# A change to a kernel

A Trainium2 kernel in raw Bass. Each change is traced through the code before it is run; then its result is given, and at the end why.

## The inputs

From the reference program:

~~~python
kernel_name = 'mk_decoder_preln_d4_seqx_r8_040d6f'
~~~

The reference program's inputs, by name, type and shape:

~~~text
x: float32 [8, 128, 128]
ctx_1024: float32 [8, 128, 128]
mask_BxS2_bf1: bool [8, 128]
L0_attn_ln_w: float32 [128]
L0_attn_ln_b: float32 [128]
L0_attn_W_in: float32 [128, 512]
L0_attn_conv_w: float32 [256, 1, 4]
L0_attn_conv_b: float32 [256]
L0_attn_W_xproj: float32 [256, 136]
L0_attn_W_dt: float32 [8, 256]
L0_attn_b_dt: float32 [256]
L0_attn_A_log: float32 [256, 64]
L0_attn_D: float32 [256]
L0_attn_W_out: float32 [256, 128]
L0_xattn_W_q: float32 [128, 128]
L0_xattn_W_kv: float32 [128, 256]
L0_xattn_W_c: float32 [128, 128]
L0_ffn_gate_weight: float32 [8, 128]
L0_ffn_w_gate: float32 [8, 64, 128]
L0_ffn_w_up: float32 [8, 64, 128]
L0_ffn_w_down: float32 [8, 128, 64]
L0_ffn_ws_gate: float32 [128, 128]
L0_ffn_ws_up: float32 [128, 128]
L0_ffn_ws_down: float32 [128, 128]
L1_attn_qkv_w: float32 [384, 128]
L1_attn_qkv_b: float32 [384]
L1_attn_proj_w: float32 [128, 128]
L1_attn_proj_b: float32 [128]
L1_attn_rel_pos_emb: float32 [255, 128]
L1_xattn_W: float32 [128, 256]
L1_xattn_b: float32 [128]
L1_ffn_Wg: float32 [128, 16]
L1_ffn_bg: float32 [16]
L1_ffn_bias: float32 [16]
L1_ffn_W1: float32 [16, 128, 256]
L1_ffn_b1: float32 [16, 256]
L1_ffn_W2: float32 [16, 256, 128]
L1_ffn_b2: float32 [16, 128]
L2_attn_wq: float32 [128, 128]
L2_attn_wk: float32 [128, 32]
L2_attn_wv: float32 [128, 32]
L2_attn_wo: float32 [128, 128]
L2_xattn_w_sim: float32 [384]
L2_xattn_b_sim: float32 [1]
L2_xattn_W_qv: float32 [512, 128]
L2_xattn_b_qv: float32 [128]
L2_ffn_ln1_w: float32 [128]
L2_ffn_ln1_b: float32 [128]
L2_ffn_ln2_w: float32 [128]
L2_ffn_ln2_b: float32 [128]
L2_ffn_Wqkv: float32 [128, 384]
L2_ffn_bqkv: float32 [384]
L2_ffn_Wo: float32 [128, 128]
L2_ffn_bo: float32 [128]
L2_ffn_gate_W: float32 [128, 8]
L2_ffn_fc1_w: float32 [8, 512, 128]
L2_ffn_fc1_b: float32 [8, 512]
L2_ffn_fc2_w: float32 [8, 128, 512]
L2_ffn_fc2_b: float32 [8, 128]
L3_attn_W_attn: float32 [128, 256]
L3_attn_b_attn: float32 [256]
L3_attn_W_k2: float32 [128, 128]
L3_attn_b_k2: float32 [128]
L3_attn_W_proj: float32 [128, 128]
L3_attn_b_proj: float32 [128]
L3_xattn_Wq: float32 [128, 128]
L3_xattn_bq: float32 [128]
L3_xattn_Wk: float32 [128, 128]
L3_xattn_bk: float32 [128]
L3_xattn_Wv: float32 [128, 128]
L3_xattn_bv: float32 [128]
L3_xattn_Wo: float32 [128, 128]
L3_xattn_bo: float32 [128]
L3_ffn_shared_up: float32 [512, 128]
L3_ffn_shared_gate: float32 [512, 128]
L3_ffn_shared_down: float32 [128, 512]
L3_ffn_routed_up: float32 [7, 512, 128]
L3_ffn_routed_gate: float32 [7, 512, 128]
L3_ffn_routed_down: float32 [7, 128, 512]
L3_ffn_router_w: float32 [7, 128]
~~~

## The kernel

This version passes the check below. Parts that the changes do not touch are left out, as marked.

~~~python
from contextlib import ExitStack
import numpy as np
import concourse.bass as bass
from concourse import mybir
F32 = mybir.dt.float32
BF16 = mybir.dt.bfloat16
U8 = mybir.dt.uint8
U32 = mybir.dt.uint32
I32 = mybir.dt.int32
ACT = mybir.ActivationFunctionType
ALU = mybir.AluOpType
AX = mybir.AxisListType
B, S, D = 8, 128, 128
T = B * S
HALF = 512
H, DH = 16, 8
HG = 4
NG = H // HG
EPS = 1e-5
NEG = -1.0e30
BIG = float(2 ** 30)
INNER, STATE, RANK, TAPS = 256, 64, 8, 4
IC = INNER // 128
FREQ = S // 2 + 1
PAIRS, QUADS = 64, 16
ROW = D + 2
BLOCKS = {"L1f": 31, "L2f": 23, "L3f": 22}
class Steps:
    def __init__(self, sem):
        self.sem, self.n, self.i, self.k = sem, 0, None, 0
    def inc(self, instruction):
        instruction.then_inc(self.sem, 1)
        if self.i is None:
            self.n += 1
            return self.n
        self.k += 1
        return self.i * self.per + (self.n + self.k)
    def done(self, engine, instruction):
        engine.wait_ge(self.sem, self.inc(instruction))
# ... lines 40 to 45 left out
class Tally:
    def __init__(self, sem):
        self.sem, self.n, self.base = sem, 0, 0
# ... lines 49 to 53 left out
class Ring:
    def __init__(self, sem, depth, spare=0):
        self.sem, self.depth, self.spare = sem, depth, spare
        self.start = depth + spare
    def ended(self, n):
        return n + (self.start + 1)
    def free(self, n):
        return n + (self.spare + 1)
def layout(name_shapes):
    table, at = {}, 0
    for name, n in name_shapes:
        table[name] = (at, n)
# ... lines 66 to 84 left out
         ("dft", S), ("dft_swapped", S), ("corr_same", S), ("corr_swapped", S), ("roll_same", S), ("roll_swapped", S),
         ("L3f_router", 7)]
ROWS = [("L1a_bv", D), ("L1a_bo", D), ("L1x_b", D), ("L1f_bg", 16), ("L1f_bias", 16), ("L2x_b", D), ("L2x_bsim", 1),
        ("L2f_bv", D), ("L2f_bo", D), ("L3a_bo", D),
        ("L3x_bq", D), ("L3x_bk", D), ("L3x_bv", D), ("L3x_bo", D)]
# ... lines 90 to 95 stand in the diff
        self.n_norm = self.n_attn = self.n_tail = self.n_moe = self.n_route = 0
        def sb(name, shape, dt=F32):
            return ctx.enter_context(nc.sbuf_tensor(name, shape, dt))
        def sem(name):
            return ctx.enter_context(nc.semaphore(name))
        self.X = sb("X", [S, B, D])
        self.XN = sb("XN", [S, B, D])
# ... lines 103 to 105 left out
        self.O = sb("O", [S, B, D])
        self.mamba_pack = sb("mamba_pack", [128, MAMBA_N])
        self.small_pack = sb("small_pack", [128, SMALL_N])
        self.row_pack = sb("row_pack", [128, ROWS_N])
        self.neghalf, self.scratch = sb("neghalf", [S, B]), sb("scratch", [S, 1])
        self.identb = sb("identb", [128, 128], BF16)
        self.causalb, self.strictb = sb("causalb", [S, S], BF16), sb("strictb", [S, S], BF16)
        self.flipb = sb("flipb", [S, S], BF16)
        self.causal = lambda g, b: [(self.identb[:], bcast_mid(self.causalb[:], HG))]
        self.strict = lambda g, b: [(self.identb[:], bcast_mid(self.strictb[:], HG))]
        self.onesb, self.not_earlierb = sb("onesb", [S, S], BF16), sb("not_earlierb", [S, S], BF16)
        self.run_on = sb("run_on", [128, 17 * 16])
        self.slots_set = sem("slots_set")
        self.rel = sb("rel", [128, 2, D])
        self.pos_bias = sb("pos_bias", [S, H, S])
        self.mask8 = sb("mask8", [128, T], U8)
        self.masked_cos, self.masked_sin = sb("masked_cos", [D, B, S]), sb("masked_sin", [D, B, S])
        self.q_mask, self.k_mask = sb("q_mask", [128, T], BF16), sb("k_mask", [128, T], BF16)
        self.bias_loaded = sem("bias_loaded")
        self.ctx_mean = sb("ctx_mean", [D, B])
        self.loaded_x, self.loaded_mamba, self.loaded_rest = sem("loaded_x"), sem("loaded_mamba"), sem("loaded_rest")
        self.loaded_small = sem("loaded_small")
        self.stored = sem("stored")
        self.pe_steps, self.act_steps = Steps(sem("pe_steps")), Steps(sem("act_steps"))
        self.dve_steps, self.pool_steps = Steps(sem("dve_steps")), Steps(sem("pool_steps"))
        self.stats_ready, self.rstd_ready = sem("stats_ready"), sem("rstd_ready")
        self.normed, self.turned = sem("normed"), sem("turned")
# ... lines 133 to 136 left out
        self.proj, self.evac = sem("proj"), sem("evac")
        self.n_proj = self.n_evac = self.n_values = 0
# ... lines 139 to 150 left out
        self.sb, self.sem = sb, sem
# ... lines 152 to 159 left out
    def w(self, name, rows=slice(0, 128)):
        for table, pack in ((MAMBA_AT, self.mamba_pack), (SMALL_AT, self.small_pack)):
            if name in table:
                at, n = table[name]
                return pack[rows, at:at + n]
        raise KeyError(name)
    def row(self, name):
        at, n = ROWS_AT[name]
        return self.row_pack[:, at:at + n]
def bcast_mid(ap, n):
    return ap.unsqueeze(1).to_broadcast([ap.shape[0], n, ap.shape[1]])
# ... lines 171 to 173 left out
    for _ in range(times):
        nc.tensor.matmul(out, m.identb[:], bcast_mid(m.identb[:], HG), start=True, stop=True)
def start_stage(nc, m):
    d = m.dram
    with nc.Block() as block:
        @block.sync
        def _(sp):
            sp.dma_start(m.X[:], d["x"]).then_inc(m.loaded_x, 16)
            sp.dma_start(m.mamba_pack[:], d["mamba"]).then_inc(m.loaded_mamba, 16)
            sp.dma_start(m.row_pack[:], d["rows"].to_broadcast([128, ROWS_N])).then_inc(m.loaded_rest, 16)
            sp.dma_start(m.CT[:], d["ctx_feat"]).then_inc(m.loaded_rest, 16)
            sp.dma_start(m.CTOK[:], d["ctx_tok"]).then_inc(m.loaded_rest, 16)
            sp.dma_start(m.rel[:], d["rel_pos"]).then_inc(m.loaded_rest, 16)
            sp.dma_start(m.mask8[:], d["mask"].to_broadcast([128, T])).then_inc(m.loaded_rest, 16)
        @block.gpsimd
        def _(pool):
            nc.gpsimd.memset(m.neghalf[:], -0.5)
        @block.tensor
        def _(pe):
            for ring in m.rings["tensor"]:
                pe.sem_inc(ring.sem, ring.start)
        @block.scalar
        def _(act):
            for ring in m.rings["scalar"]:
                act.sem_inc(ring.sem, ring.start)
        @block.vector
        def _(dve):
# ... lines 201 to 203 left out
            m.dve_steps.done(dve, nc.vector.memset(m.k_mask[:], 0.0))
            nc.vector.memset(m.q_mask[32:33, :], 1.0)
            nc.vector.memset(m.k_mask[32:33, :], BIG)
            dve.wait_ge(m.loaded_x, 16)
            dve.wait_ge(m.loaded_mamba, 16)
            nc.vector.tensor_copy(m.identb[:], m.w("ident"))
def norm_stage(nc, m, src, dst, weight=None, bias=None):
    with ExitStack() as ctx:
# ... lines 212 to 218 stand in the diff
        self.stats = ctx.enter_context(nc.sbuf_tensor(f"stats{n}", [S, B, 6], F32))
# ... lines 220 to 226 stand in the diff
        HB = B // 2
        def copy_turned(engine, half):
            out, in_ = m.XNT[:, half * HALF:(half + 1) * HALF], ps[:, half * HALF:(half + 1) * HALF]
            if engine is nc.vector:
                if weight is None:
# ... lines 232 to 239 left out
        def _(dve):
            for half in range(2):
# ... lines 242 to 246 left out
                dve.wait_ge(m.dve_steps.sem, v)
                for b in batches:
                    v = m.dve_steps.inc(nc.vector.bn_aggr(mv[:, b, :], stats[:, b, :]))
                dve.wait_ge(m.dve_steps.sem, v)
                bs = slice(half * HB, (half + 1) * HB)
                nc.vector.tensor_scalar(ve[:, bs], mv[:, bs, 1], EPS, None, ALU.add).then_inc(m.stats_ready, 1)
# ... lines 253 to 257 left out
            dve.wait_ge(m.turned, 2 * n + 1)
            copy_turned(nc.vector, 0)
        @block.gpsimd
        def _(pool):
            for half in range(2):
                bs = slice(half * HB, (half + 1) * HB)
                pool.wait_ge(m.stats_ready, 2 * n + half + 1)
                nc.gpsimd.tensor_tensor(rstd[:, bs], ve[:, bs], m.neghalf[:, bs], ALU.pow).then_inc(m.rstd_ready, 1)
# ... lines 266 to 271 left out
                t = nc.tensor.transpose(ps[:, b * S:(b + 1) * S], dst[:, b, :], m.w("ident"))
# ... lines 273 to 277 left out
        def _(act):
            act.wait_ge(m.turned, 2 * n + 2)
            copy_turned(nc.scalar, 1)
def project(nc, m, jobs):
    with ExitStack() as ctx:
        ps = [ctx.enter_context(nc.psum_tensor(f"proj_ps{m.n_proj}_{i}", [128, HALF], F32)) for i in range(4)]
        block = ctx.enter_context(nc.Block())
# ... lines 285 to 290 left out
        def _(pe):
            for u, (j, half) in enumerate(units):
                weights, sources = jobs[j][1:3]
                if u >= 4:
                    pe.wait_ge(m.evac, base_e + u - 3)
                for i, (w, s) in enumerate(zip(weights, sources)):
                    t = nc.tensor.matmul(ps[u % 4][0:w.shape[1], :], w, s[:, cols(half)], start=(i == 0),
                                         stop=(i == len(weights) - 1))
                t.then_inc(m.proj, 1)
        @block.scalar
        def _(act):
            for u, (j, half) in enumerate(units):
                out, weights, sources, bias, func = (*jobs[j], None)[:5]
# ... lines 304 to 313 left out
def attention_inputs(nc, m, parts, v_source=None, v_weight=None, v_bias=None, turn=None, fresh=False):
    call = m.n_proj
    slots = 2 if turn else 4
    units = [(j, half) for j in range(len(parts)) for half in range(2)]
    with ExitStack() as ctx:
        ps = [[ctx.enter_context(nc.psum_tensor(f"in_ps{call}_{i}_{k}", [128, HALF], F32))
               for k in range(2 if turn else 1)] for i in range(slots)]
# ... lines 321 to 324 left out
        block = ctx.enter_context(nc.Block())
# ... lines 326 to 349 left out
        def copy_values(half, with_bias):
            bs = slice(4 * half, 4 * half + 4)
            out, in_ = m.V[:, bs, :, 0:DH], heads(pv[:, bs, :])
            if with_bias:
                bias = v_bias.rearrange("p (h d) -> p h d", h=H).unsqueeze(1).to_broadcast([S, B // 2, H, DH])
# ... lines 355 to 373 left out
        def _(pool):
            if fresh:
                nc.gpsimd.memset(m.V[:, :, :, DH:DH + 1], 1.0)
                nc.gpsimd.memset(m.V[:, :, :, DH + 1:], 0.0)
            if turn:
                for u, (j, half) in enumerate(units):
                    pool.wait_ge(m.evac, base_e + u + 1)
                    out = parts[j][0][:, cols(half)].rearrange("p (b s) -> p b s", b=B // 2)
                    nc.gpsimd.tensor_tensor(out, out, swapped[u][:], ALU.add)
        @block.scalar
        def _(act):
            if not turn:
                for u, (j, half) in enumerate(units):
                    out, bias = parts[j][0][:, cols(half)], parts[j][3]
# ... lines 388 to 393 left out
def attend(nc, m, QT, KT, O, bias, beside=None):
# ... lines 395 to 397 left out
    UNITS = B * NG
    with ExitStack() as ctx:
        sb = lambda name, shape, dt=F32: ctx.enter_context(nc.sbuf_tensor(f"{name}_a{call}", shape, dt))
        ps = lambda name, shape: ctx.enter_context(nc.psum_tensor(f"{name}{call}", shape, F32))
# ... lines 402 to 409 left out
        block = ctx.enter_context(nc.Block())
        ident = m.w("ident")
        @block.gpsimd
        def _(pool):
            for b in range(B):
                if beside is not None and b >= 2:
                    beside(pool, b - 2)
                if b >= 2:
                    pool.wait_ge(m.scored, U0 + (b - 1) * NG)
                nc.gpsimd.tensor_tensor(KH[b % 2][:], bcast_mid(KT[:, b * S:(b + 1) * S], HG),
                                        bcast_last(m.w("head_mask"), S), ALU.mult).then_inc(m.kh_ready, 1)
# ... lines 421 to 512 left out
        def _(act):
            def exp(u):
# ... lines 515 to 517 left out
                for j in range(HG):
                    t = nc.scalar.activation(shifted[u % 4][:, j, :], scores[u % 4][:, j, :], ACT.Exp, scale=-1.0,
                                             bias=nmax[:, u % 4, j:j + 1])
                t.then_inc(m.exped, 1)
            def evacuate(b):
# ... lines 523 to 525 left out
                nc.scalar.activation(POs[b % 2][:], PO[:], ACT.Copy).then_inc(m.po_copied, 1)
# ... lines 527 to 533 left out
def out_project(nc, m, O, weight, bias_row=None, bias_times=1.0, target=None, norm=None):
    Y = m.X if target is None else target
    n = m.n_tail
    m.n_tail += 1
    with ExitStack() as ctx:
        OT = ctx.enter_context(nc.sbuf_tensor(f"OT{n}", [D, T], F32))
        ps = ctx.enter_context(nc.psum_tensor(f"tail_t{n}", [D, T], F32))
        py = ctx.enter_context(nc.psum_tensor(f"tail_y{n}", [S, B, D], F32))
        norm = Norm(nc, m, ctx, *(norm or (m.X, m.XN)))
        block = ctx.enter_context(nc.Block())
# ... lines 544 to 548 left out
        def _(pe):
            for b in range(B):
                t = nc.tensor.transpose(ps[:, b * S:(b + 1) * S], O[:, b, :], m.w("ident"))
                if b % 4 == 3:
                    t.then_inc(m.proj, 1)
            for b in range(B):
# ... lines 555 to 557 left out
                if b % 4 == 3:
                    t.then_inc(m.proj, 1)
        @block.scalar
        def _(act):
            for half in range(2):
                act.wait_ge(m.proj, base_p + half + 1)
                nc.scalar.activation(OT[:, halves[half]], ps[:, halves[half]], ACT.Copy).then_inc(m.evac, 1)
        @block.vector
        def _(dve):
            if bias_row is not None:
                m.dve_steps.done(dve, nc.vector.scalar_tensor_tensor(
                    out=Y[:], in0=bcast_mid(bias_row, B), scalar=bias_times, in1=Y[:], op0=ALU.mult, op1=ALU.add))
        def add(dve, half):
            dve.wait_ge(m.proj, base_p + 3 + half)
            bs = slice(4 * half, 4 * half + 4)
# ... lines 573 to 634 stand in the diff
        norm = Norm(nc, m, ctx, m.X, m.XN)
        block = ctx.enter_context(nc.Block())
        base = m.n_proj
        m.n_proj += 2
        @block.tensor
        def _(pe):
            for b in range(B):
                for k, (source, w) in enumerate(terms):
                    t = nc.tensor.matmul(py[:, b, :], source(b), w, start=(k == 0), stop=(k == len(terms) - 1))
                if b % 4 == 3:
                    t.then_inc(m.proj, 1)
        @block.vector
        def _(dve):
            if bias_row is not None:
                m.dve_steps.done(dve, nc.vector.tensor_tensor(m.X[:], m.X[:], bcast_mid(bias_row, B), ALU.add))
        def add(dve, half):
            dve.wait_ge(m.proj, base + half + 1)
            bs = slice(4 * half, 4 * half + 4)
            return m.dve_steps.sem, m.dve_steps.inc(
                nc.vector.tensor_tensor(m.X[:, bs, :], m.X[:, bs, :], py[:, bs, :], ALU.add))
        norm.emit(block, add)
def mamba_stage(nc, m):
    norm_stage(nc, m, m.X, m.XN)
    norm_stage(nc, m, m.XN, m.O, m.w("ln_w"), m.w("ln_b"))
    with ExitStack() as outer:
        sb = lambda name, shape, dt=F32: outer.enter_context(nc.sbuf_tensor(name, shape, dt))
        u, gate, delta, du = (sb(name, [128, IC, T]) for name in ("u", "gate", "delta", "du"))
        A = sb("A", [128, IC, STATE])
        A_pairs = sb("A_pairs", [128, IC, QUADS, 2, STATE])
        D_order = sb("D_order", [128, IC, 128])
        B2, C2 = sb("B2", [128, T]), sb("C2", [128, T])
# ... lines 666 to 673 stand in the diff
        ps = lambda name, rows=128: ctx.enter_context(nc.psum_tensor(name, [rows, HALF], F32))
        padded = [sb(f"padded{c}", [128, B, S + TAPS - 1]) for c in range(IC)]
        conv = sb("conv", [128, IC, T])
        dt_low = sb("dt_low", [RANK, T])
        low, e, w, ln_w = (m.small_pack[:, k * IC * T:(k + 1) * IC * T].rearrange("p (c t) -> p c t", c=IC)
# ... lines 679 to 692 left out
        HB = B // 2
        halves = range(2)
        block = ctx.enter_context(nc.Block())
        @block.sync
        def _(sp):
            for h in halves:
                sp.wait_ge(du_ready, h + 1)
                for c in range(IC):
                    rows = m.dram["du_rows"][h * HB:(h + 1) * HB, c, :, :].rearrange("b r t -> r b t")
                    sp.dma_start(rows, du[:, c, cols[h]].rearrange("r (b t) -> r b t", b=HB)).then_inc(du_stored[h], 16)
        @block.tensor
        def _(pe):
            for ps, at, done, copied in ((Xp, 0, x_done, x_copied), (Gp, INNER, g_done, g_copied)):
                for h in halves:
                    for c in range(IC):
                        if h:
                            pe.wait_ge(copied, c + 1)
                        weight = W_in[:, at + c * 128:at + (c + 1) * 128]
                        nc.tensor.matmul(ps[c][:], weight, m.XNT[:, cols[h]], start=True, stop=True).then_inc(done, 1)
# ... lines 712 to 730 left out
        def _(act):
# ... lines 732 to 745 left out
            for h in halves:
# ... lines 747 to 754 left out
                for c in range(IC):
                    act.wait_ge(delta_done, h * IC + c + 1)
                    nc.scalar.activation(delta[:, c, cols[h]], Dp[c][:], ACT.Identity,
                                         bias=m.w("b_dt")[:, c:c + 1]).then_inc(delta_copied, 1)
# ... lines 759 to 765 left out
        def _(dve):
# ... lines 767 to 805 left out
            for h in halves:
# ... lines 807 to 810 left out
                nc.vector.tensor_tensor(at(du, h), at(delta, h), at(u, h), ALU.mult).then_inc(du_ready, 1)
        @block.gpsimd
        def _(pool):
            for c in range(IC):
                nc.gpsimd.memset(padded[c][:, :, 0:TAPS - 1], 0.0).then_inc(pads_ready, 1)
            nc.gpsimd.tensor_tensor(m.X[:], m.X[:], m.XN[:], ALU.add)
            nc.gpsimd.memset(Cz[:], 0.0)
            pool.wait_ge(a_ready, 1)
            for c in range(IC):
# ... lines 820 to 859 stand in the diff
    with ExitStack() as ctx:
        sb = lambda name, shape, dt=F32: ctx.enter_context(nc.sbuf_tensor(name, shape, dt))
        h = [m.small_pack[:, 0:S * PAIRS], sb("h1", [128, S * PAIRS])[:]]
        at_token = [a.rearrange("p (x t) -> p x t", t=S) for a in h]
        flat = lambda a: a.rearrange("p b d -> p (b d)")
        ring = [flat(m.XN[:]), m.XNT[:], flat(m.O[:]), flat(m.masked_cos[:]), flat(m.masked_sin[:]),
                flat(m.pos_bias[:, 0:H // 2, :]), flat(m.pos_bias[:, H // 2:, :])]
        R = len(ring)
        ring = [a.rearrange("p (s i t) -> p s i t", s=2, i=4) for a in ring]
# ... lines 869 to 880 stand in the diff
            rows = m.dram["du_rows"]
            for k in range(TILES):
                b, c, side, q = place(k)
                if k % (TILES // 2) == 0:
                    sp.wait_ge(du_stored[k // (TILES // 2)], 16 * IC)
                if k >= R:
                    sp.wait_ge(scanned, k - R + 1)
                first = ((b * IC + c) * 128 + 64 * side + 8 * q) * S
                for j in range(2):
# ... lines 890 to 897 stand in the diff
                b = place(k)[0]
# ... lines 899 to 904 stand in the diff
                if p >= 2:
                    pe.wait_ge(scanned, 2 * p - DEEP + 2)
                else:
                    pe.wait_ge(zeroed, DEEP)
                    if p == 1:
                        pe.wait_ge(scanned, 1)
# ... lines 911 to 921 left out
            def gather(n, part):
                b = n // IC
                if part == 0:
                    pe.wait_ge(scanned, (n + 1) * PER)
# ... lines 926 to 934 left out
                if part == 2:
                    t.then_inc(summed, 1)
            def fill(n, slot):
                if slot and n:
                    pe.wait_ge(y_copied, n)
                out = YT[:, 2:4, :] if slot else Y[:, 2:4, :, :]
                for _ in range(2 if slot else 8):
                    nc.tensor.matmul(out, m.identb[:], m.q_mask[:, 0:2 * S], start=True, stop=True)
            def turn_back(n):
                b, c = n // IC, n % IC
                pe.wait_ge(sum_copied, n + 1)
                if n >= 2:
                    pe.wait_ge(y_copied, n - 1)
                for j in range(2):
                    rows = slice(64 * j, 64 * j + 64)
                    for half in range(2):
                        at = slice(64 * half, 64 * half + 64)
                        nc.tensor.matmul(YT[rows, n % 2, at], D_order[:, c, rows],
                                         u[:, c, b * S + 64 * half:b * S + 64 * half + 64], start=True, stop=False)
# ... lines 954 to 968 stand in the diff
                if b:
                    act.wait_ge(summed, IC * b)
                for j in range(2):
                    rows = slice(64 * j, 64 * j + 64)
                    first = Cz[rows, 0, j:j + 1]
                    window = bass.AP(first.tensor, first.offset, [first.ap[0], [16 * 32, 8], [34, 16]])
                    t = nc.scalar.activation(window, C2[rows, b * S:(b + 1) * S].rearrange("p (i m) -> p i m", i=8),
                                             ACT.Copy)
                t.then_inc(c_placed, 1)
            def copy_sum(n):
                act.wait_ge(summed, n + 1)
                nc.scalar.activation(Ys[n % 2][:], Y[:, n % 2, :, :], ACT.Copy).then_inc(sum_copied, 1)
            def copy_y(n):
                b, c = n // IC, n % IC
                if n == 0:
                    for stored in du_stored:
                        act.wait_ge(stored, 16 * IC)
                act.wait_ge(sum_turned, n + 1)
                nc.scalar.activation(du[:, c, b * S:(b + 1) * S], YT[:, n % 2, :], ACT.Copy).then_inc(y_copied, 1)
            place_c(0)
            for k in range(TILES + 11):
                if k < TILES:
                    act.wait_ge(multiplied, k + 1)
                    x = decay[k % DEEP][:, :, :, 1:S].rearrange("p s i t -> p (s i) t")
                    nc.scalar.activation(x, x, ACT.Exp).then_inc(decayed, 1)
                if k >= 15 and k % 8 == 7 and (k - 15) // 8 < UNITS:
                    copy_sum((k - 15) // 8)
                if k % 16 == 7 and 0 < k // 16 < B:
# ... lines 997 to 1006 stand in the diff
                dve.wait_ge(decayed, k + 1)
                dve.wait_ge(fed, k + 1)
                if n >= 2 and k % PER == 0:
                    dve.wait_ge(summed, n - 1)
# ... lines 1011 to 1016 stand in the diff
        self.onehot = onehot
        self.n = n = m.n_route
        m.n_route += 1
        self.EP = EP = 16 if E > 8 else 8
        sb = lambda name, shape, dt=F32: ctx.enter_context(nc.sbuf_tensor(f"{name}_r{n}", shape, dt))
# ... lines 1022 to 1024 left out
        self.ps = ps if ps is not None else ctx.enter_context(nc.psum_tensor(f"logits{n}", [S, B, EP], F32))
    def emit(self, block):
        nc, m, n, E, EP, kind, comb = self.nc, self.m, self.n, self.E, self.EP, self.kind, self.comb
        val, eq, best, index, indexf = self.val, self.eq, self.best, self.index, self.indexf
        wt, tmp, ps = self.wt, self.tmp, self.ps
# ... lines 1030 to 1091 left out
        def _(pe):
            for b in range(B):
                t = nc.tensor.matmul(ps[:, b, 0:E], m.XNT[:, b * S:(b + 1) * S], self.weight, start=True, stop=True)
            t.then_inc(m.logits_done, 1)
# ... lines 1096 to 1107 left out
def sparse_stage(nc, m, layer, routed, FC, kind, func, weights, source, rows=(), b2=None, gated=False, last=False,
                 residual=None, affine=None):
    E, EP = routed, 16 if routed > 8 else 8
# ... lines 1111 to 1114 left out
    F = FC * 128
# ... lines 1116 to 1122 left out
    slots = m.dram[f"slots_{layer}"]
    results = m.dram["results"][0:2 * T + NB * 128, :]
    with ExitStack() as ctx:
        sb = lambda name, shape, dt=F32: ctx.enter_context(nc.sbuf_tensor(f"{name}_s{call}", shape, dt))
        bank = lambda name: ctx.enter_context(nc.psum_tensor(f"{name}_s{call}", [128, HALF], F32))
        sem = lambda name: m.tally(name)
        onehot = sb("onehot", [S, EP, 16], BF16)
        seen, place, count = sb("seen", [S, N]), sb("place", [S, EP, 16]), sb("count", [S, EP, 16])
        blocks, ends, first = sb("blocks", [S, EP]), sb("ends", [S, EP]), sb("first", [S, EP])
# ... lines 1132 to 1134 left out
        W = [space[:, i * WIDTH:(i + 1) * WIDTH] for space in dead for i in range(space.shape[1] // WIDTH)]
        W += [sb(f"W{i}", [128, WIDTH])[:] for i in range(2)]
        DEEP = len(W)
# ... lines 1138 to 1143 left out
        Y = [bank(f"Y{i}") for i in range(2)]
# ... lines 1145 to 1155 left out
        norm = None if last else Norm(nc, m, ctx, m.X, m.XN)
# ... lines 1157 to 1162 left out
        turned, turned_copied, up_done, acted, hid_ready = (
            sem(n) for n in ("turned", "turned_copied", "up_done", "acted", "hid_ready"))
# ... lines 1165 to 1173 left out
        block = ctx.enter_context(nc.Block())
# ... lines 1175 to 1177 left out
            def _(pool):
                nc.gpsimd.tensor_tensor(m.X[:], m.X[:], residual[:], ALU.add).then_inc(residual_added.sem, residual_added.by(1))
# ... lines 1180 to 1296 left out
                    t = nc.tensor.transpose(norm.ps[0:EP, b * S:(b + 1) * S], comb[:, b, :], m.w("ident"))
# ... lines 1298 to 1320 left out
        def _(act):
# ... lines 1322 to 1330 left out
            else:
# ... lines 1332 to 1335 left out
                for j in range(NB):
# ... lines 1337 to 1339 left out
                    for fc in range(FC):
                        t = nc.scalar.activation(hid[j % HIDS][:, fc, :], G[j % UPS][:, fc * 128:(fc + 1) * 128], func,
                                                 bias=W[j % DEEP][:, down + F + fc:down + F + fc + 1])
                    t.then_inc(acted.sem, acted.by(1))
        @block.vector
        def _(dve):
# ... lines 1346 to 1369 left out
            def gate(u, out):
# ... lines 1371 to 1428 left out
            def _(dve):
                for half in range(2):
                    combine(dve, half)
# ... lines 1432 to 1439 left out
        sb = lambda name, shape, dt=F32: ctx.enter_context(nc.sbuf_tensor(f"{name}_f0", shape, dt))
# ... lines 1441 to 1443 left out
        at = lambda c: slice(c * 128, (c + 1) * 128)
# ... lines 1445 to 1479 left out
            def _(act):
                for u, (c, half) in enumerate(units):
                    act.wait_ge(m.proj, base_p + u + 1)
                    nc.scalar.activation(hid[:, c, cols(half)], G[u % 2][:], ACT.Silu)
                    nc.scalar.activation(up[:, c, cols(half)], U[u % 2][:], ACT.Copy).then_inc(m.evac, 1)
            @block.gpsimd
            def _(pool):
                for u, (c, half) in enumerate(units):
                    pool.wait_ge(m.evac, base_e + u + 1)
                    x = hid[:, c, cols(half)]
                    nc.gpsimd.tensor_tensor(x, x, up[:, c, cols(half)], ALU.mult).then_inc(hid_ready, 1)
# ... lines 1491 to 1509 left out
        sb = lambda name, shape, dt=F32: ctx.enter_context(nc.sbuf_tensor(f"{name}_x0", shape, dt))
# ... lines 1511 to 1528 left out
        attend(nc, m, QT, KT, m.O, bias=hidden, beside=split_bias)
    out_project(nc, m, m.O, m.w("L0x_o"))
def attention1(nc, m):
    with ExitStack() as ctx:
        sb = lambda name, shape, dt=F32: ctx.enter_context(nc.sbuf_tensor(f"{name}_a1", shape, dt))
# ... lines 1534 to 1536 left out
        attend(nc, m, QT, KT, m.O,
               bias=lambda g, b: [(m.flipb[:], part[:, g * HG:(g + 1) * HG, :]) for part in m.pos_parts])
# ... lines 1539 to 1548 left out
        sb = lambda name, shape, dt=F32: ctx.enter_context(nc.sbuf_tensor(f"{name}_a2", shape, dt))
# ... lines 1550 to 1553 left out
        attend(nc, m, QT, KT, m.O, bias=m.causal)
    out_project(nc, m, m.O, m.w("L2a_o"))
def bidirectional2(nc, m):
    with ExitStack() as outer:
        sb = lambda name, shape, dt=F32: outer.enter_context(nc.sbuf_tensor(f"{name}_x2", shape, dt))
# ... lines 1559 to 1565 left out
        with ExitStack() as ctx:
            sim = ctx.enter_context(nc.psum_tensor("sim", [S, B, S], F32))
            small = ctx.enter_context(nc.psum_tensor("small_x2", [S, 256], F32))
# ... lines 1569 to 1604 left out
                    nc.tensor.transpose(small[0:B, 128:256], best[:], m.w("ident")).then_inc(m.proj, 2)
                @block.scalar
                def _(act):
                    act.wait_ge(steps.sem, v["shift"])
                    nc.scalar.activation(P[:], P[:], ACT.Exp).then_inc(m.evac, 1)
                    act.wait_ge(steps.sem, v["bshift"])
                    nc.scalar.activation(batt[:], batt[:], ACT.Exp).then_inc(m.evac, 1)
        with ExitStack() as ctx:
            pt = ctx.enter_context(nc.psum_tensor("pt_x2", [S, T], F32))
            hat = ctx.enter_context(nc.psum_tensor("hat", [D, T], F32))
            small = ctx.enter_context(nc.psum_tensor("small2", [S, 256], F32))
# ... lines 1616 to 1621 left out
                    nc.tensor.transpose(small[:, 0:B], batt[:], m.w("ident", slice(0, B))[:, 0:B]).then_inc(m.proj, 1)
                    for b in range(B):
                        t = nc.tensor.transpose(pt[:, b * S:(b + 1) * S], P[:, b, :], m.w("ident"))
# ... lines 1625 to 1661 left out
def block2(nc, m):
    norm_stage(nc, m, m.XN, m.O, m.w("L2n1_w"), m.w("L2n1_b"))
    with ExitStack() as ctx:
        sb = lambda name, shape, dt=F32: ctx.enter_context(nc.sbuf_tensor(f"{name}_b2", shape, dt))
# ... lines 1666 to 1668 left out
        attend(nc, m, QT, KT, m.O, bias=m.causal)
    out_project(nc, m, m.O, m.w("L2f_o"), m.row("L2f_bo"), target=m.XN,
                norm=(m.XN, m.O, m.w("L2n2_w"), m.w("L2n2_b")))
# ... lines 1672 to 1675 left out
        sb = lambda name, shape, dt=F32: ctx.enter_context(nc.sbuf_tensor(f"{name}_a3", shape, dt))
# ... lines 1677 to 1680 left out
        attend(nc, m, QT, KT, m.O, bias=m.causal)
# ... lines 1682 to 1687 left out
                def _(pe):
                    for b in range(B):
                        t = nc.tensor.transpose(later[0:S - 1, b, :], m.XNT[:, b * S + 1:(b + 1) * S], m.w("ident"))
                    t.then_inc(m.proj, 1)
                @block.vector
                def _(dve):
                    dve.wait_ge(m.proj, base + 1)
                    v4 = lambda a: a.rearrange("p b (h d) -> p b h d", h=H)
                    for b in range(B):
                        heads = lambda a: a[0:S - 1, b, :].rearrange("p (h d) -> p h d", h=H)
                        nc.vector.tensor_tensor(m.V[0:S - 1, b, :, 0:DH], heads(later), heads(m.O), ALU.subtract)
        attend(nc, m, QT, K2T, O2, bias=m.strict)
        with nc.Block() as block:
            @block.vector
            def _(dve):
                nc.vector.scalar_tensor_tensor(out=m.O[:], in0=O2[:], scalar=m.w("row1"), in1=m.O[:], op0=ALU.mult,
                                               op1=ALU.add)
# ... lines 1705 to 1709 left out
        sb = lambda name, shape, dt=F32: outer.enter_context(nc.sbuf_tensor(f"{name}_x3", shape, dt))
# ... lines 1711 to 1758 left out
            def _(pe):
                pe.wait_ge(steps.sem, v["sums"])
                nc.tensor.matmul(pc[:], sums[:], m.w("corr_same"), start=True, stop=False)
                nc.tensor.matmul(pc[:], sums_swapped[:], m.w("corr_swapped"), start=False, stop=True).then_inc(m.proj, 1)
                pe.wait_ge(steps.sem, v["wvec"])
                nc.tensor.transpose(pw[:, 0:128], wvec[:], m.w("ident")).then_inc(m.proj, 1)
                pe.wait_ge(steps.sem, v["wT"])
                nc.tensor.matmul(pw[:, 128:256], m.w("dft"), wT[:], start=True, stop=True)
                nc.tensor.matmul(pw[:, 256:384], m.w("dft_swapped"), wT[:], start=True, stop=True).then_inc(m.proj, 1)
            @block.scalar
            def _(act):
                m.load_table(act, ACT.Exp)
                act.wait_ge(steps.sem, v["shift"])
                nc.scalar.activation(wt[:], wt[:], ACT.Exp).then_inc(m.evac, 2)
# ... lines 1773 to 1788 left out
        block = ctx.enter_context(nc.Block())
# ... lines 1790 to 1811 left out
        def _(dve):
            for k in range(3):
                for half in range(2):
                    dve.wait_ge(lin_done, 2 * k + half + 1)
                    bs = slice(4 * half, 4 * half + 4)
                    nc.vector.tensor_tensor(tok[k][:, bs, :], pl[k % 2][:, bs, :],
                                            bcast_mid(m.row("L3x_b" + "qkv"[k]), B // 2), ALU.add).then_inc(tok_ready, 1)
        @block.scalar
        def _(act):
            for u, (k, w, x, half) in enumerate(units):
                act.wait_ge(m.proj, base_p + u + 1)
                nc.scalar.activation(transforms[k][:, cols(half)], pt[u % 4][:], ACT.Copy).then_inc(m.evac, 1)
# ... lines 1824 to 1834 left out
            def _(sp):
                if stages < 3:
                    sp.wait_ge(m.bias_loaded, 16)
                if stages < N_STAGES:
                    for half in range(2):
                        bs = slice(half * (B // 2), (half + 1) * (B // 2))
                        sp.dma_start(dram["out"][:, bs, :], m.X[:, bs, :]).then_inc(m.stored, 16)
                sp.wait_ge(m.stored, 32)
# ... lines 1843 to 1845 left out
def pack(table, total, arrays, rows=128):
    out = np.zeros((rows, total), np.float32)
    for name, (at, n) in table.items():
# ... lines 1849 to 1858 left out
    row, at = 32 * g + 8 * q + 4 * j + r, 64 * j + 32 * (g // 2) + 8 * q + 4 * (g % 2) + r
# ... lines 1860 to 1951 left out
    rel = np.zeros((2 * S, D), np.float32)
# ... lines 1953 to 1961 left out
    gate, up, down = (np.concatenate([i[f"L3_ffn_routed_{n}"], i[f"L3_ffn_shared_{n}"][None]]).transpose(0, 2, 1)
                      for n in ("gate", "up", "down"))
# ... lines 1964 to 1967 left out
def kernel(**inputs):
# ... lines 1969 to 1982 left out
    dram = {name: nc.dram_tensor(name, list(v.shape), mybir.dt.from_np(v.dtype), kind="ExternalInput").ap()
            for name, v in arrays.items()}
    dram["rel_table"] = nc.dram_tensor("rel_table", [H, 2 * S], F32, kind="Internal").ap()
    dram["du_rows"] = nc.dram_tensor("du_rows", [B, IC, 128, S], F32, kind="Internal").ap()
    for layer, blocks in BLOCKS.items():
        dram[f"slots_{layer}"] = nc.dram_tensor(f"slots_{layer}", [blocks * 128, ROW], F32, kind="Internal").ap()
    dram["results"] = nc.dram_tensor("results", [2 * T + max(BLOCKS.values()) * 128, D], F32, kind="Internal").ap()
# ... lines 1990 to 1993 left out
~~~

## The check

Each version is built for the chip and then run in the instruction-level simulator with its race detector on. The run must end, and the outputs must be finite and agree with the reference within bounds. A version can fail by a data race, a semaphore race, a deadlock, NaN or inf, wrong values, a read of memory that it has not written, or a refusal by the build. The simulator fills memory that was never written with NaN and refuses most reads of bytes that still belong to an earlier tile.

## Change 1, to the kernel above

~~~diff
--- before.py
+++ after.py
@@ -90,6 +90,7 @@
 MAMBA_AT, MAMBA_N = layout(MAMBA)
 SMALL_AT, SMALL_N = layout(SMALL)
 ROWS_AT, ROWS_N = layout(ROWS)
+FIRST = SMALL_AT["rope2c"][0]
 class Model:
     def __init__(self, nc, ctx, dram):
         self.nc, self.dram = nc, dram
@@ -212,7 +213,7 @@
         norm = Norm(nc, m, ctx, src, dst, weight, bias)
         norm.emit(ctx.enter_context(nc.Block()))
 class Norm:
-    def __init__(self, nc, m, ctx, src, dst, weight=None, bias=None):
+    def __init__(self, nc, m, ctx, src, dst, weight=None, bias=None, ps=None):
         n = m.n_norm
         m.n_norm += 1
         self.nc, self.m, self.n, self.src, self.dst, self.weight, self.bias = nc, m, n, src, dst, weight, bias
@@ -220,7 +221,7 @@
         self.mv = ctx.enter_context(nc.sbuf_tensor(f"mv{n}", [S, B, 2], F32))
         self.ve = ctx.enter_context(nc.sbuf_tensor(f"ve{n}", [S, B], F32))
         self.rstd = ctx.enter_context(nc.sbuf_tensor(f"rstd{n}", [S, B], F32))
-        self.ps = ctx.enter_context(nc.psum_tensor(f"norm_ps{n}", [D, T], F32))
+        self.ps = ps if ps is not None else ctx.enter_context(nc.psum_tensor(f"norm_ps{n}", [D, T], F32))
     def emit(self, block, complete=None):
         nc, m, n, src, dst, ps = self.nc, self.m, self.n, self.src, self.dst, self.ps
         stats, mv, ve, rstd, weight, bias = self.stats, self.mv, self.ve, self.rstd, self.weight, self.bias
@@ -573,62 +574,6 @@
             return m.dve_steps.sem, m.dve_steps.inc(
                 nc.vector.tensor_tensor(Y[:, bs, :], Y[:, bs, :], py[:, bs, :], ALU.add))
         norm.emit(block, add)
-class EarlyWork:
-    def __init__(self, nc, m, ctx, ps):
-        self.nc, self.m, self.ps = nc, m, ps[0:H, 0:2 * S]
-        self.table = ctx.enter_context(nc.sbuf_tensor("table", [128, 2, H], F32))
-        self.tableT = ctx.enter_context(nc.sbuf_tensor("tableT", [H, 2 * S], F32))
-        self.mask = m.O[:].rearrange("p b d -> p (b d)")
-    def emit(self, block):
-        nc, m, table, tableT, mask, ps = self.nc, self.m, self.table, self.tableT, self.mask, self.ps
-        summed, turned, copied, stored = (m.sem(n) for n in ("table_summed", "table_turned", "table_copied",
-                                                             "table_stored"))
-        widened = m.sem("mask_widened")
-        tab = m.dram["rel_table"]
-        @block.sync
-        def _(sp):
-            sp.wait_ge(copied, 1)
-            sp.dma_start(tab, tableT[:]).then_inc(stored, 16)
-            sp.wait_ge(stored, 16)
-            sp.dma_start(m.pos_bias[:], bass.AP(tab.tensor, tab.offset, [[1, S], [2 * S, H], [1, S]])
-                         ).then_inc(m.bias_loaded, 16)
-            for layer in ("L1f", "L2f", "L3f"):
-                slots = m.dram[f"slots_{layer}"]
-                sp.dma_start(slots, m.dram["slots"][0:slots.shape[0], :]).then_inc(m.slots_set, 16)
-        @block.vector
-        def _(dve):
-            dve.wait_ge(m.loaded_rest, 80)
-            nc.vector.tensor_reduce(table[:], m.rel[:].rearrange("p c (h d) -> p c h d", h=H), AX.X,
-                                    ALU.add).then_inc(summed, 1)
-        @block.tensor
-        def _(pe):
-            pe.wait_ge(summed, 1)
-            for c in range(2):
-                t = nc.tensor.transpose(ps[:, c * 128:(c + 1) * 128], table[:, c, :], m.w("ident"))
-            t.then_inc(turned, 1)
-            pe.wait_ge(copied, 1)
-        @block.scalar
-        def _(act):
-            act.wait_ge(m.loaded_rest, 80)
-            nc.scalar.activation(mask, m.mask8[:], ACT.Copy).then_inc(widened, 1)
-            act.wait_ge(widened, 1)
-            nc.scalar.activation(m.q_mask[0:1, :], mask[0:1, :], ACT.Copy)
-            nc.scalar.activation(m.k_mask[0:1, :], mask[0:1, :], ACT.Copy, scale=-BIG)
-            act.wait_ge(turned, 1)
-            nc.scalar.activation(tableT[:], ps, ACT.Copy).then_inc(copied, 1)
-        @block.gpsimd
-        def _(pool):
-            nc.gpsimd.memset(m.onesb[:], 1.0)
-            m.pool_steps.done(pool, nc.gpsimd.memset(m.run_on[:], 1.0))
-            nc.gpsimd.memset(m.run_on[:, 0:16 * 16].rearrange("p (e g) -> p e g", g=16)[:, :, 0], 0.0)
-            pool.wait_ge(widened, 1)
-            pool.wait_ge(m.loaded_small, 16)
-            view = mask.rearrange("p (b s) -> p b s", b=B)
-            for out, name in ((m.masked_cos, "rope0c"), (m.masked_sin, "rope0s")):
-                nc.gpsimd.tensor_tensor(out[:], view, bcast_mid(m.w(name), B), ALU.mult)
-            for out, name in ((m.causalb, "causal"), (m.strictb, "strict"), (m.flipb, "flip")):
-                nc.gpsimd.tensor_copy(out[:], m.w(name))
-            nc.gpsimd.tensor_scalar(m.not_earlierb[:], m.w("causal"), 0.0, -1.0, ALU.is_gt, ALU.add)
 def add_products(nc, m, terms, bias_row=None):
     with ExitStack() as ctx:
         py = ctx.enter_context(nc.psum_tensor(f"sum_y{m.n_proj}", [S, B, D], F32))
@@ -666,8 +611,7 @@
         Cz = sb("Cz", [128, S, 32])
         du_stored = [m.sem(f"du_stored{h}") for h in range(2)]
         mamba_inputs(nc, m, u, gate, delta, du, A, A_pairs, D_order, B2, C2, Cz, du_stored)
-        scan_block(nc, m, u, delta, du, A_pairs, D_order, B2, C2, Cz, du_stored)
-        mamba_output(nc, m, gate, du)
+        scan_block(nc, m, u, gate, delta, du, A_pairs, D_order, B2, C2, Cz, du_stored)
 def mamba_inputs(nc, m, u, gate, delta, du, A, A_pairs, D_order, B2, C2, Cz, du_stored):
     with ExitStack() as ctx:
         sb = lambda name, shape, dt=F32: ctx.enter_context(nc.sbuf_tensor(name, shape, dt))
@@ -820,40 +764,7 @@
                 nc.gpsimd.tensor_tensor(A_pairs[:, c, :, :, :].rearrange("p i j n -> p (i j) n"),
                                         bcast_mid(A[:, c, :], 2 * QUADS), bcast_last(m.w("pair_rows"), STATE), ALU.mult)
                 nc.gpsimd.tensor_scalar(D_order[:, c, :], m.w("order"), m.w("Dskip")[:, c:c + 1], None, ALU.mult)
-def mamba_output(nc, m, gate, y):
-    W_out = m.w("W_out").rearrange("p (c n) -> p c n", c=IC)
-    with ExitStack() as ctx:
-        py = ctx.enter_context(nc.psum_tensor("mamba_y", [S, B, D], F32))
-        norm = Norm(nc, m, ctx, m.X, m.XN)
-        early = EarlyWork(nc, m, ctx, norm.ps)
-        gated = m.sem("mamba_gated")
-        block = ctx.enter_context(nc.Block())
-        base = m.n_proj
-        m.n_proj += 2
-        @block.vector
-        def _(dve):
-            for half in range(2):
-                at = slice(half * HALF, (half + 1) * HALF)
-                for c in range(IC):
-                    nc.vector.tensor_tensor(y[:, c, at], y[:, c, at], gate[:, c, at], ALU.mult).then_inc(gated, 1)
-        @block.tensor
-        def _(pe):
-            for b in range(B):
-                if b % 4 == 0:
-                    pe.wait_ge(gated, 2 * (b // 4 + 1))
-                for c in range(IC):
-                    t = nc.tensor.matmul(py[:, b, :], y[:, c, b * S:(b + 1) * S], W_out[:, c, :], start=(c == 0),
-                                         stop=(c == IC - 1))
-                if b % 4 == 3:
-                    t.then_inc(m.proj, 1)
-        early.emit(block)
-        def add(dve, half):
-            dve.wait_ge(m.proj, base + half + 1)
-            bs = slice(4 * half, 4 * half + 4)
-            return m.dve_steps.sem, m.dve_steps.inc(
-                nc.vector.tensor_tensor(m.X[:, bs, :], m.X[:, bs, :], py[:, bs, :], ALU.add))
-        norm.emit(block, add)
-def scan_block(nc, m, u, delta, du, A_pairs, D_order, B2, C2, Cz, du_stored):
+def scan_block(nc, m, u, gate, delta, du, A_pairs, D_order, B2, C2, Cz, du_stored):
     UNITS, PER, DEEP = B * IC, 8, 3
     TURNS = [0, 10, 21, 32]
     TILES = UNITS * PER
@@ -869,12 +780,25 @@
         Ys = [sb(f"Ys{k}", [128, 2, PAIRS]) for k in range(2)]
         decay = [ctx.enter_context(nc.psum_tensor(f"decay{k}", [128, 2, 4, S], F32)) for k in range(DEEP)]
         Y = ctx.enter_context(nc.psum_tensor("Y", [128, 4, 2, PAIRS], F32))
+        py = decay[2][:].rearrange("p s i t -> p (s i) t")
+        norm = Norm(nc, m, ctx, m.X, m.XN, ps=decay[0][:].rearrange("p s i t -> p (s i t)"))
+        table, tableT = sb("table", [128, 2, H]), sb("tableT", [H, 2 * S])
+        table_ps = Y[0:H, 2:4, :, :].rearrange("p a b c -> p (a b c)")
+        mask = m.O[:].rearrange("p b d -> p (b d)")
+        W_out = m.w("W_out").rearrange("p (c n) -> p c n", c=IC)
+        tab = m.dram["rel_table"]
+        base = m.n_proj
+        m.n_proj += 2
         YT = ctx.enter_context(nc.psum_tensor("YT", [128, 4, S], F32))
         spread_loaded = [m.sem(f"spread_loaded{k}") for k in range(R)]
         multiplied, decayed, fed, scanned, c_placed, summed, sum_copied, sum_turned, y_copied, zeroed = (
             m.sem(f"scan_{n}") for n in ("multiplied", "decayed", "fed", "scanned", "c_placed", "summed",
                                          "sum_copied", "sum_turned", "y_copied", "zeroed"))
+        table_summed, table_turned, table_copied, table_stored = (
+            m.sem(f"table_{n}") for n in ("summed", "turned", "copied", "stored"))
+        gated, widened, loaded_first = m.sem("mamba_gated"), m.sem("mask_widened"), m.sem("loaded_first")
         place = lambda k: (k // (2 * PER), k // PER % 2, k % 2, k % PER // 2)
+        free = lambda i: max(k for k in range(TILES) if k % R == i) + 1
         block = ctx.enter_context(nc.Block())
         @block.sync
         def _(sp):
@@ -890,8 +814,19 @@
                     sp.dma_start(ring[k % R][64 * j:64 * j + 64],
                                  bass.AP(rows.tensor, rows.offset + first + 4 * j * S,
                                          [[0, 64], [32 * S, 2], [S, 4], [1, S]])).then_inc(spread_loaded[k % R], 16)
+                if k == 2 * R:
+                    sp.wait_ge(table_copied, 1)
+                    sp.dma_start(tab, tableT[:]).then_inc(table_stored, 16)
             sp.wait_ge(summed, UNITS - 1)
-            sp.dma_start(m.small_pack[:], m.dram["small"]).then_inc(m.loaded_small, 16)
+            sp.dma_start(m.small_pack[:, 0:FIRST], m.dram["small"][:, 0:FIRST]).then_inc(loaded_first, 16)
+            sp.dma_start(m.small_pack[:, FIRST:], m.dram["small"][:, FIRST:]).then_inc(m.loaded_small, 16)
+            sp.wait_ge(table_stored, 16)
+            sp.wait_ge(scanned, free(6))
+            sp.dma_start(m.pos_bias[:], bass.AP(tab.tensor, tab.offset, [[1, S], [2 * S, H], [1, S]])
+                         ).then_inc(m.bias_loaded, 16)
+            for layer in ("L1f", "L2f", "L3f"):
+                slots = m.dram[f"slots_{layer}"]
+                sp.dma_start(slots, m.dram["slots"][0:slots.shape[0], :]).then_inc(m.slots_set, 16)
         @block.gpsimd
         def _(pool):
             for k in range(TILES):
@@ -899,6 +834,18 @@
                 pool.wait_ge(spread_loaded[k % R], 32 * (k // R + 1))
                 x = ring[k % R].rearrange("p s i t -> p (s i) t")
                 nc.gpsimd.tensor_tensor(x, x, bcast_mid(B2[:, b * S:(b + 1) * S], PER), ALU.mult).then_inc(fed, 1)
+            nc.gpsimd.memset(m.onesb[:], 1.0)
+            m.pool_steps.done(pool, nc.gpsimd.memset(m.run_on[:], 1.0))
+            nc.gpsimd.memset(m.run_on[:, 0:16 * 16].rearrange("p (e g) -> p e g", g=16)[:, :, 0], 0.0)
+            pool.wait_ge(widened, 1)
+            pool.wait_ge(loaded_first, 16)
+            view = mask.rearrange("p (b s) -> p b s", b=B)
+            for out, name, i in ((m.masked_cos, "rope0c", 3), (m.masked_sin, "rope0s", 4)):
+                pool.wait_ge(scanned, free(i))
+                nc.gpsimd.tensor_tensor(out[:], view, bcast_mid(m.w(name), B), ALU.mult)
+            for out, name in ((m.causalb, "causal"), (m.strictb, "strict"), (m.flipb, "flip")):
+                nc.gpsimd.tensor_copy(out[:], m.w(name))
+            nc.gpsimd.tensor_scalar(m.not_earlierb[:], m.w("causal"), 0.0, -1.0, ALU.is_gt, ALU.add)
         @block.tensor
         def _(pe):
             def multiply(p):
@@ -954,15 +901,41 @@
                         t = nc.tensor.matmul(YT[rows, n % 2, at], Ys[n % 2][:, half, :],
                                              m.w("alternate")[:, rows], start=False, stop=True)
                 t.then_inc(sum_turned, 1)
+            def project(b):
+                for c in range(IC):
+                    t = nc.tensor.matmul(py[:, b, :], du[:, c, b * S:(b + 1) * S], W_out[:, c, :], start=(c == 0),
+                                         stop=(c == IC - 1))
+                return t
             for p in range(TILES // 2 + 5):
                 if p < TILES // 2:
                     multiply(p)
+                if p == 0:
+                    pe.wait_ge(table_summed, 1)
+                    for c in range(2):
+                        t = nc.tensor.transpose(table_ps[:, c * 128:(c + 1) * 128], table[:, c, :], m.w("ident"))
+                    t.then_inc(table_turned, 1)
+                if p == 4:
+                    pe.wait_ge(table_copied, 1)
+                if p == TILES // 2 + 3:
+                    pe.wait_ge(gated, 2)
+                    for b in range(B // 2):
+                        t = project(b)
+                    t.then_inc(m.proj, 1)
+                if p == TILES // 2 + 4:
+                    pe.wait_ge(gated, 4)
+                    project(B - 4)
                 if p >= 8 and p % 4 == 0:
                     turn_back((p - 8) // 4)
+                if p == TILES // 2:
+                    fill(UNITS - 1, 0)
                 if p >= 5 and (p - 5) // 4 < UNITS and p % 4 != 0:
                     gather((p - 5) // 4, (p - 5) % 4)
                 if 5 <= p < TILES // 2 and p % 4 != 3:
                     fill((p - 5) // 4, p % 4)
+            project(B - 3)
+            project(B - 2)
+            pe.wait_ge(gated, 5)
+            project(B - 1).then_inc(m.proj, 1)
         @block.scalar
         def _(act):
             def place_c(b):
@@ -997,10 +970,33 @@
                     place_c(k // 16)
                 if k >= 18 and k % 8 == 2 and (k - 18) // 8 < UNITS:
                     copy_y((k - 18) // 8)
+                if k == 1:
+                    act.wait_ge(table_turned, 1)
+                    nc.scalar.activation(tableT[:], table_ps, ACT.Copy).then_inc(table_copied, 1)
+                if k == TILES + 3:
+                    act.wait_ge(scanned, free(2))
+                    nc.scalar.activation(mask, m.mask8[:], ACT.Copy).then_inc(widened, 1)
+                    act.wait_ge(widened, 1)
+                    nc.scalar.activation(m.q_mask[0:1, :], mask[0:1, :], ACT.Copy)
+                    nc.scalar.activation(m.k_mask[0:1, :], mask[0:1, :], ACT.Copy, scale=-BIG)
+        def gate_at(dve, c, first, end):
+            at = slice(first * S, end * S)
+            dve.wait_ge(y_copied, IC * (end - 1) + c + 1)
+            nc.vector.tensor_tensor(du[:, c, at], du[:, c, at], gate[:, c, at], ALU.mult).then_inc(gated, 1)
+        def add(dve, half):
+            if half == 1:
+                gate_at(dve, IC - 1, B - 1, B)
+            dve.wait_ge(m.proj, base + half + 1)
+            bs = slice(4 * half, 4 * half + 4)
+            return m.dve_steps.sem, m.dve_steps.inc(
+                nc.vector.tensor_tensor(m.X[:, bs, :], m.X[:, bs, :], py[:, bs, :], ALU.add))
         @block.vector
         def _(dve):
             for k in range(DEEP):
                 nc.vector.memset(decay[k][:, :, :, 0:1], 0.0).then_inc(zeroed, 1)
+            dve.wait_ge(m.loaded_rest, 80)
+            nc.vector.tensor_reduce(table[:], m.rel[:].rearrange("p c (h d) -> p c h d", h=H), AX.X,
+                                    ALU.add).then_inc(table_summed, 1)
             for k in range(TILES):
                 n, (_, _, side, q) = k // PER, place(k)
                 out = h[n % 2][:, (4 * side + q) * T:(4 * side + q + 1) * T]
@@ -1011,6 +1007,11 @@
                 nc.vector.tensor_tensor_scan(out, decay[k % DEEP][:].rearrange("p s i t -> p (s i t)"),
                                              ring[k % R].rearrange("p s i t -> p (s i t)"), 0.0, ALU.mult,
                                              ALU.add).then_inc(scanned, 1)
+            for c in range(IC):
+                gate_at(dve, c, 0, B // 2)
+            for c in range(IC):
+                gate_at(dve, c, B // 2, B - c)
+        norm.emit(block, add)
 class Route:
     def __init__(self, nc, m, ctx, E, weight, kind, comb, rows=(), onehot=None, ps=None):
         self.nc, self.m, self.E, self.weight, self.kind, self.comb, self.rows = nc, m, E, weight, kind, comb, rows
~~~

### Trace

1. Hunks in order.
- `FIRST`: column offset of "rope2c" in `small_pack`.
- `Norm` takes an optional `ps`.
- `EarlyWork` and `mamba_output` are removed. Their work moves into `scan_block`, which gains `gate`.
- Aliases: `py` = `decay[2]`, `norm.ps` = `decay[0]`, `table_ps` = `Y[0:H, 2:4]`, `mask` = `m.O` = `ring[2]`. New semaphores `table_*`, `gated`, `widened`, `loaded_first`; helper `free(i)`.
- SP: table store at k=14, split load of `small_pack`, load of `pos_bias`, slot DMAs.
- Pool: mask products into `ring[3]`, `ring[4]`, constant copies.
- PE: table transposes, `project`, an extra `fill(15, 0)`.
- ACT: `tableT` copy at k=1, mask widening at k=131.
- DVE: table reduce, `gate_at`, `add`, `norm.emit`.

2. Numbers and PSUM space. TILES=128, R=7, UNITS=16. `free(2)`: 121%7=2 gives 122. `free(3)`=123, `free(4)`=124, `free(5)`=125, `free(6)`=126. Each `decay` is 4 KiB per partition, two banks, six in all. `Y` is 4·2·64·4 = 2048 bytes and `YT` is 2048 bytes, so eight banks as before. The aliases add none. `table_ps` is [16, 256] fp32 inside the bank of `Y`. SBUF grows by about 1.5 KiB, and the total cannot be formed from the printed lines.

3. Table path. DVE waits `loaded_rest` 80, all five DMAs, then reduces. PE at p=0 waits `table_summed` and transposes into `table_ps`. ACT at k=1 waits `table_turned` and copies. Can PE write the bank of `Y` during that copy? The first `gather` and `fill` come at p=5, and `pe.wait_ge(table_copied, 1)` stands at p=4. Is there a cycle? ACT at k=0,1 needs only `multiply(0)`, issued before the transposes, and the reduce precedes all scans. SP waits `table_copied` at k=14 and `table_stored` before reading `tab`. This path is ordered.

4. `pos_bias` load over `ring[5]`, `ring[6]`. SP waits `summed` 15 and `scanned` 126. The last uses are tiles 124 and 125, and scans increment one at a time from DVE, so 126 covers both. Each scan waited on `fed`, which covers Pool's writes.

5. Mask into `ring[2]`. ACT waits `scanned` 122, which covers tile 121. Pool waits `widened`, then `scanned` 123 and 124 before overwriting `masked_cos` and `masked_sin`. `mask8` needs `loaded_rest`: ACT waited on `table_turned`, which chains through `table_summed` to DVE's wait on 80. That chain carries the order.

6. Split load. `small_pack[:, 0:S*PAIRS]` is `h[0]`, last used by unit 14, and `sp.wait_ge(summed, UNITS - 1)` still precedes both DMAs. Pool waits only `loaded_first`. Whether "rope0c", "rope0s", "causal", "strict" and "flip" lie below `FIRST` depends on the layout lines, which are left out. So is any later wait on `loaded_small`.

7. Gating of `du`. The calls and their `y_copied` thresholds:
- (0,0,4): 7; (1,0,4): 8.
- (0,4,8): 15; (1,4,7): 14.
- (1,7,8), inside `add` for half 1: 16.

`copy_y(n)` with n=2b+c gives count n+1, so each range is complete, and together they cover every (c, b) once. `copy_y(0)` waited on `du_stored`, so the earlier DMA reads of `du` are done. PE waits `gated` 2 for b=0..3, 4 for b=4..6, and 5 for b=7, which match.

8. Deadlock in the tail? `gated` 3 needs `copy_y(14)` at k=130, which needs `turn_back(14)` at p=64, ahead of the wait at p=68. `gated` 5 needs `copy_y(15)` at k=138, which needs `turn_back(15)` at p=68. That needs `copy_sum(15)` at k=135 and `gather(15, ·)` at p=65..67. At p=67 `gated` 2 needs only scans and `y_copied` 8. The k=131 work on ACT waits on `scanned` and on itself. No cycle forms.

9. `py` and `norm.ps` over `decay`. The gates follow all scans on DVE, and `gather(15, ·)` at p=65 waits `scanned` (15+1)·8 = 128, if part 0 is reached. The call is `gather((p-5)//4, (p-5)%4)`, so p=65 gives part 0. The projections at p=67 therefore follow every scan and every Exp. In `py`, b=0..3 is the first bank and b=4..7 the second. `add(0)` reads the first after `proj` base+1, while PE writes only the second. `add(1)` waits base+2. The norm transposes into `decay[0]` come later still. `ring[0]` (`XN`) and `ring[1]` (`XNT`) are rewritten only after `add`.

10. Reader of `q_mask`. `fill` runs `nc.tensor.matmul(out, m.identb[:], m.q_mask[:, 0:2 * S], ...)`, so it reads partition 0 of `q_mask`. The moved ACT line `nc.scalar.activation(m.q_mask[0:1, :], mask[0:1, :], ACT.Copy)` writes partition 0 at k=131, now in the same block. Before the change a block boundary lay between them. What orders the write after the last fills?
- The old fills run for p<64 with p%4≠3; the last is p=62, `fill(14, 2)`.
- ACT at k=130 runs `copy_y(14)`, waiting `sum_turned` 15, incremented by the last matmul of `turn_back(14)` at p=64. The Trainium skill (TensorE: Matmul & The Clock Gate) states that matmuls start and end in program order, so all fills up to p=62 are covered.

11. The new fill. At p=64 the order is `turn_back(14)`, then `if p == TILES // 2: fill(UNITS - 1, 0)`. These eight matmuls are issued after the increment ACT waited on. ACT's waits before the k=131 write are `multiplied` 128 (k=127, from p=63), `summed` 15 (`copy_sum(14)` at k=127), `sum_turned` 15, `scanned` 122 and `widened` 1. None comes from a PE instruction after p=64's `turn_back`. The next such wait, `summed` 16, is at k=135, after the write. In the other direction, `fill` with slot 0 has no wait, and PE never waits on anything ACT raises after the write until `turn_back(15)`. The read of `q_mask[0, 0:256]` by PE and the write by ACT are unordered: a data race in SBUF.

12. Does the same fill collide in the bank of `Y`? `turn_back(14)` waited `sum_copied` 15, so ACT's read for unit 14 is finished, and `copy_sum(15)` waits `summed` 16. The `YT` bank is untouched because slot is 0. No second conflict arises here.

13. Removed waits. `pe.wait_ge(copied, 1)` reappears at p=4. Pool's wait on `loaded_small` is replaced, and step 6 leaves that open on unprinted lines. `onesb`, `run_on` and `k_mask` have no printed reader in this block.

14. Weighing. Counts, aliases and the tail order close in steps 3 to 9. Step 11 shows a missing edge in the semaphore graph on every schedule: both engines are released by `turn_back(14)`. The fill output is unused, so values would stay right, but the race detector should report the `q_mask` access. The open question of step 6 ranks below it. The forecast is a data race.

Verdict before the run: it fails with a data race (chance of passing: 10 in 100).

### Result

The version failed with a data race.

~~~text
RaceCondition: Single-core race (core 0)
WRITE(q_mask) without proper synchronization with prior op READ(q_mask) which is PE instruction #3310, but this WRITE is only synchronized with PE instructions through #3302.
Prior Instruction I-4546 :  PE Matmult out=[dt.float32@Y_set+256:[[512, 128], [1, 256]]] in=[dt.bfloat16@q_mask_set:[[1024, 128], [1, 256]], dt.bfloat16@identb_set:[[128, 128], [1, 128]]] start_tensor_calc=True stop_tensor_calc=True tile_size=(128, 128) tile_position=(0, 0) 
Current Instruction I-5055 : ACT Activation wait:S[mask_widened]>=1 out=[dt.bfloat16@q_mask_set:[[1024, 1], [1, 1024]]] in=[dt.float32@O_set:[[1024, 1], [1, 1024]], 0, 1, 0] func=ActivationFunctionType.Copy 
~~~

## Trying a fix

Step 11 found it: I-4546, PE #3310, is a `fill(UNITS - 1, 0)` matmul reading `q_mask`; I-5055 writes it, ordered only through #3302. The write must follow `copy_sum(15)`, whose `summed` wait covers the fill. Step 13's dropped `loaded_small` wait leaves the same missing order for later weight readers.

~~~diff
--- before.py
+++ after.py
@@ -847,4 +847,5 @@
                 nc.gpsimd.tensor_copy(out[:], m.w(name))
             nc.gpsimd.tensor_scalar(m.not_earlierb[:], m.w("causal"), 0.0, -1.0, ALU.is_gt, ALU.add)
+            pool.wait_ge(m.loaded_small, 16)
         @block.tensor
         def _(pe):
@@ -974,5 +975,5 @@
                     act.wait_ge(table_turned, 1)
                     nc.scalar.activation(tableT[:], table_ps, ACT.Copy).then_inc(table_copied, 1)
-                if k == TILES + 3:
+                if k == TILES + 7:
                     act.wait_ge(scanned, free(2))
                     nc.scalar.activation(mask, m.mask8[:], ACT.Copy).then_inc(widened, 1)
~~~

At k=135 `copy_sum(15)` waits `summed` 16, raised by PE at p=67 after the fill, so both mask writes follow. PE needs only `gated` 2 there, from `y_copied` 8, so no cycle forms. Pool's added wait needs only a DMA that SP issues after `summed` 15. The counts and space stay unchanged. The remaining risks are the unprinted pack layout, the SBUF total and later readers; passing is likelier than not. Chance of passing: 77 in 100.

The patched version passed the check.

The run confirms that both hunks together pass; nothing was run on a chip. Moving the block to `k == TILES + 7` cures the race and keeps the fill. It orders more than the fault needs: the widening and Pool's mask products now also wait for `summed` 16, though moving the `q_mask` write alone would do. The `loaded_small` hunk guesses that no left-out line waits, and no run tested it alone.

## Why change 1 failed

A write must be ordered after every earlier read of the same bytes; the race message states this rule. In the earlier kernel a block boundary lay between the reads in `fill` and the `q_mask` write. The change put the write into the same block and added `fill(UNITS - 1, 0)` after `turn_back(14)`, whose last matmul raises the last PE increment that ACT waits on before the write.

A chip would likely not be harmed (not run): the fill's product lands in `Y[:, 2:4, :, :]`, which no printed line reads after the table copy at k=1.

The trace in hindsight. The forecast of the trace was right, and step 11 decided it. Step 10 rightly cleared the older fills.

One clause of step 11 deserves a recount: "PE never waits on anything ACT raises after the write until `turn_back(15)`". At p=67 PE waits on `gated` 2, and at p=68 on `gated` 4 before `turn_back(15)`; neither comes through a later ACT increment, as `y_copied` 15 is raised at k=130. The clause therefore stands on recount.

Step 6 rested on left-out layout lines, and the race report does not settle it. The patched version passed with Pool's later `loaded_small` wait added, so its run does not show whether that wait was missing.

To carry over. When work from a later block is merged into an earlier one, list every reader of each moved write's target, filler matmuls included. Check that each read is ordered before the write: the writer waits, directly or through another engine, on an increment that comes only after the read is complete, or, for a read by an engine's own instruction such as a `fill` matmul (not by a DMA), a block boundary lies between them.
